# A change to a kernel

A Trainium2 kernel in Tile for eight cores. Each change is traced through the code before it is run; then its result is given, and at the end why.

## The inputs

From the reference program:

~~~python
kernel_name = 'mk_xattn_seq_d2_seqx_r4_a4f9e6'
~~~

The reference program's inputs, by name, type and shape, before any split over the cores:

~~~text
x: bfloat16 [2, 1024, 256]
ctx_1024: bfloat16 [2, 77, 256]
L0_xattn_Wq: bfloat16 [256, 256]
L0_xattn_bq: bfloat16 [256]
L0_xattn_Wk: bfloat16 [256, 256]
L0_xattn_bk: bfloat16 [256]
L0_xattn_Wv: bfloat16 [256, 256]
L0_xattn_bv: bfloat16 [256]
L1_xattn_sa_in_w: bfloat16 [768, 256]
L1_xattn_sa_in_b: bfloat16 [768]
L1_xattn_sa_out_w: bfloat16 [256, 256]
L1_xattn_sa_out_b: bfloat16 [256]
L1_xattn_ln1_g: bfloat16 [256]
L1_xattn_ln1_b: bfloat16 [256]
L1_xattn_cq_w: bfloat16 [256, 256]
L1_xattn_cq_b: bfloat16 [256]
L1_xattn_ck_w: bfloat16 [256, 256]
L1_xattn_ck_b: bfloat16 [256]
L1_xattn_cv_w: bfloat16 [256, 256]
L1_xattn_cv_b: bfloat16 [256]
L1_xattn_co_w: bfloat16 [256, 256]
L1_xattn_co_b: bfloat16 [256]
L1_xattn_ln2_g: bfloat16 [256]
L1_xattn_ln2_b: bfloat16 [256]
L1_xattn_w1: bfloat16 [1024, 256]
L1_xattn_b1: bfloat16 [1024]
L1_xattn_w2: bfloat16 [256, 1024]
L1_xattn_b2: bfloat16 [256]
L1_xattn_ln3_g: bfloat16 [256]
L1_xattn_ln3_b: bfloat16 [256]
~~~

## The kernel

This version passes the check below. Parts that the changes do not touch are left out, as marked.

~~~python
import functools
from concourse import mybir, bass
from concourse.masks import make_identity
from concourse.libnrt import (
    TRN2_NUM_CORES_PER_NODE,
    PhysicalAddress,
    get_dma_mask_from_physical,
    logical_to_physical_core_id,
)
from concourse.kernels.custom_comms.operand import DstId, remote_transfer
F32 = mybir.dt.float32
BF = mybir.dt.bfloat16
# ... lines 13 to 15 left out
AX = mybir.AxisListType
EN = mybir.EngineType
NODE = TRN2_NUM_CORES_PER_NODE
KC = 77
# ... lines 20 to 27 left out
def exchange_plan(node_id_4):
    phys_of = [logical_to_physical_core_id(lg, node_id_4, trn_type="TRN2") for lg in range(NODE)]
    progs = {}
    for lg, ps in enumerate(phys_of):
# ... lines 32 to 34 left out
        for x in (1, 2, 3):
# ... lines 36 to 41 left out
            writes.append((x - 1, pd, engines))
        progs[ps] = writes
    return progs
def kernel(tc, ins, outs):
    nc = tc.nc
    with (
        tc.sbuf_pool(name="cst", bufs=1) as cst,
        tc.sbuf_pool(name="pp", bufs=3) as pp,
        tc.sbuf_pool(name="sm", bufs=2) as sm,
# ... lines 51 to 53 left out
    ):
        xr = cst.tile([128, 2, 3, 528], BF, name="xr")
        every = cst.tile([128, 2, 8, 256], BF, name="every")
        with tc.collective(replica_groups=[list(range(8))], shared_outs=[xr[:], every[:]], sems=4) as cc:
            body(tc, nc, ins, outs, cst, pp, sm, psS, psO, psM, xr, every, cc)
def body(tc, nc, ins, outs, cst, pp, sm, psS, psO, psM, xr, every, cc):
    L0 = lambda n: ins["L0_xattn_" + n]
    L1 = lambda n: ins["L1_xattn_" + n]
    mtile = lambda shape, dt, nm: psM.tile(shape, dt, name=nm, tag="M")
    s2tile = lambda shape, dt, nm: psS.tile(shape, dt, name=nm, tag="S")
    otile = lambda: psO.tile([128, 16, 17], F32, name="O", tag="O")
# ... lines 65 to 68 left out
    x_sb = cst.tile([128, 2, 256], BF, name="x_sb")
    wq_n = cst.tile([128, 2, 256], BF, name="wq_n")
    ctx_sb = cst.tile([KC, 256], BF, name="ctx_sb")
# ... lines 72 to 78 left out
    nc.sync.dma_start(out=x_sb[:], in_=ins["x"][0].rearrange("(t p) d -> p t d", p=128))
# ... lines 80 to 97 left out
    b1r = cst.tile([4, 2, 128], BF, name="b1r")
    for i, ap in enumerate((L1("cq_b"), L1("ck_b"), sab[512:768], L1("ln2_g"), L1("ln2_b"), L1("ln3_g"), L1("ln3_b"))):
        nc.sync.dma_start(out=vB_[2 * i:2 * i + 2, :], in_=two(ap))
    for r, n in ((RSO, "sa_out_b"), (RCV, "cv_b"), (RCO, "co_b"), (RB2, "b2")):
        nc.sync.dma_start(out=rows[:, r, 0:256], in_=row1(L1(n)))
    nc.sync.dma_start(out=b1r[:], in_=L1("b1").rearrange("(f k m) -> k f m", f=2, k=4))
    sel4 = cst.tile([4, 4, 128], BF, name="sel4")
    dum = cst.tile([1, 1], F32, name="dum")
    nc.vector.memset(dum[:], 0.0)
    ident = cst.tile([128, 128], BF, name="ident")
    make_identity(nc, ident[:])
    wqM = cst.tile([128, 2, 2, 2, 128], BF, name="wqM")
    saT = cst.tile([128, 2, 768], BF, name="saT")
    cqT = cst.tile([128, 2, 256], BF, name="cqT")
    nc.vector.memset(wqM[:].bitcast(U32), 0)
    nc.vector.memset(rows[:, RZ, :], 0.0)
    nc.vector.memset(rows[:, RONE, :], 1.0)
    ones_c = cst.tile([128, 1], BF, name="ones_c")
    nc.vector.memset(ones_c[:], 1.0)
    vA0 = cst.tile([KC, 16, 17], BF, name="vA0")
    nc.vector.memset(vA0[:, :, 16:17], 1.0)
    kv = [cst.tile([128, 528], BF, name=f"kv{t}") for t in range(2)]
    kT_v = lambda ap: ap[:, 0:256].rearrange("p (h n) -> p h n", h=2)
    vA_v = lambda ap: ap[:, 256:528].rearrange("p (h e) -> p h e", e=17)
    for t in range(2):
        nc.vector.memset(vA_v(kv[t][:])[:, :, 16:17], 1.0)
    vA1 = cst.tile([KC, 16, 17], BF, name="vA1")
    nc.vector.memset(vA1[:, :, 16:17], 1.0)
    neghalf = cst.tile([128, 1], F32, name="neghalf")
    ebase = cst.tile([128, 1], F32, name="ebase")
    nc.vector.memset(neghalf[:], -0.5)
    nc.vector.memset(ebase[:], 1.2840254166877414)
    nc.gpsimd.dma_start(out=rows[:, RBV, 0:256], in_=row1(L0("bv")))
    nc.gpsimd.dma_start(out=vL_[4:6, :], in_=two(L1("ln1_g")))
    nc.gpsimd.dma_start(out=vL_[6:8, :], in_=two(L1("ln1_b")))
    nc.gpsimd.dma_start(out=vL_[0:4, :], in_=two(sab[0:512]))
    unpad = lambda ap: ap.rearrange("p (h e) -> p h e", e=16)
    par = lambda ap, e: ap.rearrange("p a (j e d) -> p a j e d", e=2, d=16)[:, :, :, e, :]
    with tc.manual_schedule(engines={EN.PE, EN.Activation, EN.DVE}):
        nc.scalar.activation(dum[:], dum[:], AF.Exp)
        nc.vector.tensor_copy(sel4[:], ident[0:4, 0:4].unsqueeze(2).to_broadcast([4, 4, 128]))
        mE = cst.tile([128, 2], F32, name="mE")
        m32 = cst.tile([128, 4], F32, name="m32")
        m8 = cst.tile([128, 8], F32, name="m8")
        nc.vector.reduce_sum(mE[:], ident[:].rearrange("p (j e d) -> p e j d", e=2, d=16), axis=AX.XY)
        nc.vector.reduce_sum(m8[:], ident[:].rearrange("p (j d) -> p j d", j=8), axis=AX.X)
        nc.vector.reduce_sum(m32[:], ident[:].rearrange("p (j d) -> p j d", j=4), axis=AX.X)
        xT = cst.tile([128, 2, 2, 128], BF, name="xT")
        px = mtile([128, 2, 2, 128], BF, "px")
        for t in range(2):
            for c in range(2):
                nc.tensor.transpose(px[:, t, c, :], x_sb[:, t, c * 128:(c + 1) * 128], ident[:])
# ... lines 150 to 154 left out
        pvec = mtile([128, 4], BF, "pvec")
        nc.tensor.transpose(pvec[:], vA_[:], ident[0:4, 0:4])
        pc = mtile([128, 2, 128], BF, "pc")
        for c in range(2):
            nc.tensor.transpose(pc[:, c, 0:KC], ctx_sb[:, c * 128:(c + 1) * 128], ident[0:KC, 0:KC])
# ... lines 160 to 162 left out
        nc.vector.tensor_tensor(out=colQ[:], in0=colA[:, 0].unsqueeze(2).to_broadcast([128, 2, 2]),
                                in1=mE[:].unsqueeze(1).to_broadcast([128, 2, 2]), op=ALU.mult)
        ctxT = cst.tile([128, 2, KC], BF, name="ctxT")
        nc.scalar.copy(ctxT[:], pc[:, :, 0:KC])
# ... lines 167 to 171 left out
        def addcol(out, ps, cols, act):
            n = out.shape[1]
            if act:
                for g in range(n):
                    nc.scalar.activation(out[:, g, :], ps[:, g, :], AF.Identity, bias=cols[:, g:g + 1])
            else:
                nc.vector.tensor_tensor(out=out, in0=ps, in1=cols.unsqueeze(2).to_broadcast([128, n, out.shape[2]]), op=ALU.add)
# ... lines 179 to 181 left out
        kT0 = cst.tile([128, 2, KC], BF, name="kT0")
        pqs = [s2tile([128, 4, 128], F32, "pq") for t in range(2)]
        qproj(pqs[0], wqM, lambda c: xT[:, 0, c, :])
        addcol(q4(qT0[0]), pqs[0][:], flat(colQ[:]), False)
        pk = mtile([128, 2, KC], F32, "pk")
        for hf in range(2):
# ... lines 188 to 192 left out
        def scores(S, np_, kT, q, jp):
            for hf in range(2):
                for b in range(2):
                    c0 = b * 512 + hf * 256
                    r = slice(64 * jp + 32 * b, 64 * jp + 32 * b + 32)
                    nc.tensor.matmul(S[0:np_, c0:c0 + 256], lhsT=kT[r, hf, :],
                                     rhs=q[r, hf, :, :].rearrange("p e n -> p (e n)"),
                                     start=True, stop=True, tile_position=(64 * jp + 32 * b, 0))
        def pvmm(O, Pm, np_, vA, jp, start, last):
            for hf in range(2):
                for b in range(2):
                    for e in range(2):
                        h = 8 * hf + 4 * jp + 2 * b + e
                        c0 = b * 512 + hf * 256 + e * 128
                        nc.tensor.matmul(O[:, h, :], lhsT=Pm[0:np_, c0:c0 + 128], rhs=vA[:, h, :],
                                         start=start, stop=start or (last and hf + b + e == 3))
        def expu(S, np_):
            Pm = pp.tile([128, 1024], BF, name="Pm")
            nc.scalar.activation(Pm[0:np_, :], S[0:np_, :], AF.Exp, scale=0.25)
            return Pm
        def step(gen, n=1):
            for _ in range(n):
                if next(gen, "end") == "end":
                    return False
            return True
        ckT = cst.tile([128, 2, 256], BF, name="ckT")
        cvT = cst.tile([128, 2, 256], BF, name="cvT")
        soT = cst.tile([128, 2, 256], BF, name="soT")
        coT = cst.tile([128, 2, 256], BF, name="coT")
        w1T = cst.tile([128, 2, 1024], BF, name="w1T")
# ... lines 223 to 229 stand in the diff
        cbB = cst.tile([128, 2, 256], F32, name="cbB")
        x1 = cst.tile([128, 2, 256], F32, name="x1")
        def evac(out, in_, act):
            (nc.scalar.copy if act else nc.vector.tensor_copy)(out, in_)
        def fill(mk, n, w=512):
            f = mk([128, 512], F32, "fill")
            for _ in range(n):
                nc.tensor.matmul(f[:, 0:w], lhsT=ident[:], rhs=sa_n[:, 0:2, :].rearrange("p a n -> p (a n)")[:, 0:w], start=True, stop=True)
        def prep_sa():
            for c in range(2):
                pt = mtile([128, 6, 128], BF, "pt")
                for o in range(6):
                    nc.tensor.transpose(pt[:, o, :], sa_n[:, o, c * 128:(c + 1) * 128], ident[:])
                evac(saT[:, c, :], pt[:].rearrange("p a n -> p (a n)"), True)
                yield
            pvl = s2tile([128, 8], BF, "pvl")
            nc.tensor.transpose(pvl[:], vL_[:], ident[0:8, 0:8])
            nc.vector.tensor_copy(colL[:], pvl[:])
            yield
        def wT(nat, na, nd, out, act):
            k = max(1, 4 // na)
            for c0 in range(0, nd, k):
                kk = min(k, nd - c0)
                pt = mtile([128, kk, na, 128], BF, "pt")
                for c in range(kk):
                    for o in range(na):
                        nc.tensor.transpose(pt[:, c, o, :], nat[:, o, (c0 + c) * 128:(c0 + c + 1) * 128], ident[:])
                evac(out[:, c0:c0 + kk, :], pt[:].rearrange("p c a n -> p c (a n)"), act)
                yield
        def prep_a(act):
            yield from wT(cq_n, 2, 2, cqT, act)
            pvb = mtile([128, 14], BF, "pvecB")
# ... lines 262 to 268 stand in the diff
            for hf in range(2):
                for c in range(2):
                    nc.tensor.matmul(pk1[:, hf, :], lhsT=ckT[:, c, hf * 128:(hf + 1) * 128], rhs=ctxT[:, c, :], start=(c == 0), stop=(c == 1))
            nc.vector.tensor_tensor(out=kT1[:], in0=pk1[:], in1=colB[:, 2:4].unsqueeze(2).to_broadcast([128, 2, KC]), op=ALU.add)
            for hf in range(2):
                nc.gpsimd.tensor_tensor(out=bd[:, hf], in0=kT1[:, hf, :].unsqueeze(1).to_broadcast([128, 8, KC]),
                                        in1=m8[:].unsqueeze(2).to_broadcast([128, 8, KC]), op=ALU.mult)
            yield
            yield from wT(so_n, 2, 2, soT, act)
            pb = mtile([128, 256], F32, "prso")
            for c in range(2):
                nc.tensor.matmul(pb[:], lhsT=colBb[:, 4 + c:5 + c].to_broadcast([128, 128]), rhs=soT[:, c, :], start=(c == 0), stop=False)
            nc.tensor.matmul(pb[:], lhsT=rows[:, RONE, 0:128], rhs=rows[:, RSO, 0:256], start=False, stop=True)
            rsoB = cst.tile([128, 256], F32, name="rsoB")
            nc.vector.tensor_copy(rsoB[:], pb[:])
            yield
            pb = mtile([128, 2, 256], F32, "pbb")
            nc.tensor.matmul(pb[:, 0], lhsT=rows[:, RONE, 0:128], rhs=rows[:, RCO, 0:256], start=True, stop=True)
            nc.tensor.matmul(pb[:, 1], lhsT=rows[:, RONE, 0:128], rhs=rows[:, RB2, 0:256], start=True, stop=True)
            nc.vector.tensor_copy(cbB[:], pb[:])
            for t in range(2):
                nc.gpsimd.tensor_tensor(out=x1[:, t, :], in0=x1[:, t, :], in1=rsoB[:], op=ALU.add)
            yield
        def prep_b(act):
            yield from wT(cv_n, 2, 2, cvT, act)
            pv1 = mtile([KC, 256], F32, "pv1")
            for c in range(2):
                nc.tensor.matmul(pv1[:], lhsT=ctxT[:, c, :], rhs=cvT[:, c, :], start=(c == 0), stop=False)
            nc.tensor.matmul(pv1[:], lhsT=rows[:, RONE, 0:KC], rhs=rows[:, RCV, 0:256], start=False, stop=True)
            evac(vA1[:, :, 0:16], unpad(pv1[:]), act)
            yield
            yield from wT(co_n, 2, 2, coT, act)
        def prep_w():
            for c in range(2):
                for o0 in range(0, 8, 4):
                    pt = mtile([128, 4, 128], BF, "pt")
                    for o in range(4):
                        nc.tensor.transpose(pt[:, o, :], w1_n[:, o0 + o, c * 128:(c + 1) * 128], ident[:])
                    nc.vector.tensor_copy(w1T[:, c, o0 * 128:(o0 + 4) * 128], pt[:].rearrange("p a n -> p (a n)"))
                    yield
            yield from wT(w2_n, 2, 8, w2T, False)
        def prep_all():
            yield from prep_a(True)
            yield from prep_b(False)
            yield from prep_w()
        prep = prep_all()
# ... lines 315 to 318 left out
        def l0_S(i):
            t, jp = LU[i]
            Ss[i] = s2tile([128, 1024], F32, "S")
            scores(Ss[i], KC, kT0, qT0[t], jp)
        def l0_PV(i):
            t, jp = LU[i]
            pvmm(O0[t], Ps[i], KC, vA0, jp, True, False)
        l0_S(0)
        l0_S(1)
        Ps[0] = expu(Ss[0], KC)
        Ps[1] = expu(Ss[1], KC)
        pv = mtile([KC, 256], F32, "pv")
        nc.tensor.matmul(pv[:], lhsT=rows[:, RONE, 0:KC], rhs=rows[:, RBV, 0:256], start=True, stop=False)
        for c in range(2):
            nc.tensor.matmul(pv[:], lhsT=ctxT[:, c, :], rhs=wv[:, c, :], start=False, stop=(c == 1))
        nc.vector.tensor_copy(vA0[:, :, 0:16], unpad(pv[:]))
        l0_S(2)
        Ps[2] = expu(Ss[2], KC)
        l0_PV(0)
        l0_S(3)
        Ps[3] = expu(Ss[3], KC)
# ... lines 340 to 344 left out
        def recip(O, out):
            nc.vector.reciprocal(out, O[:, :, 16])
        def normalize(O, rc, out_ap):
            nc.vector.tensor_tensor(out=out_ap, in0=O[:, :, 0:16],
                                    in1=rc.unsqueeze(2).to_broadcast([128, 16, 16]), op=ALU.mult)
        def flag_a(sums):
            mx = sm.tile([128, 1], F32, name="mx")
            nc.vector.tensor_reduce(mx[:], sums, axis=AX.X, op=ALU.max)
            ind = sm.tile([128, 1], BF, name="ind")
            nc.vector.tensor_scalar(ind[:], mx[:], BIG, None, op0=ALU.is_gt)
            return ind
        def flag_b(ind, nm):
            pf = mtile([1, 1], F32, "pf")
            nc.tensor.matmul(pf[:], lhsT=ind[:], rhs=ones_c[:], start=True, stop=True)
            fl = cst.tile([1, 1], I32, name="fl_" + nm)
            nc.vector.tensor_copy(fl[:], pf[:])
            return fl
        def flag(sums, nm):
            return flag_b(flag_a(sums), nm)
        def load_flag(fl):
            return nc.values_load(fl[:], engines=[EN.PE, EN.DVE, EN.Pool, EN.SP, EN.Activation])
        def slow_attention(qsel, kTl, vAl, att):
            nk = len(kTl)
            kk = kTl[0].shape[2]
            halves = [range(k0, min(k0 + 4, nk)) for k0 in range(0, nk, 4)]
            for hf in range(2):
                with tc.For_i(0, 4, 1) as j:
                    for e in range(2):
                        qs = sm.tile([128, 128], BF, name="sl_q")
                        qsel(qs, hf, j, e)
                        Sl = []
                        m = sm.tile([128, 2], F32, name="sl_m")
                        for i, ks in enumerate(halves):
                            S = mtile([128, len(ks), kk], F32, "Sslow")
                            Sl.append(S)
                            for k in ks:
                                nc.tensor.matmul(S[:, k - ks[0], :], lhsT=qs[:], rhs=kTl[k][:, hf, :], start=True, stop=True)
                            nc.vector.tensor_reduce(m[:, i:i + 1], S[:], axis=AX.XY, op=ALU.max)
                        if len(halves) == 2:
                            nc.vector.tensor_tensor(out=m[:, 0:1], in0=m[:, 0:1], in1=m[:, 1:2], op=ALU.max)
                        d = sm.tile([128, nk, kk], F32, name="sl_d", tag="sl_d")
                        for i, ks in enumerate(halves):
                            nc.vector.tensor_scalar(d[:, ks[0]:ks[-1] + 1], Sl[i][:], m[:, 0:1], None, op0=ALU.subtract)
                        df = d[:].rearrange("p a b -> p (a b)")
                        Pq = sm.tile([128, nk, kk], BF, name="sl_p", tag="sl_p")
                        nc.gpsimd.tensor_tensor(out=Pq[:].rearrange("p a b -> p (a b)"), in0=ebase[:].to_broadcast([128, nk * kk]), in1=df, op=ALU.pow)
                        pt = mtile([128, nk, 128], BF, "sl_t")
                        for k in range(nk):
                            nc.tensor.transpose(pt[0:kk, k, :], Pq[:, k, :], ident[:])
                        PT = sm.tile([128, nk, 128], BF, name="sl_pt", tag="sl_pt")
                        nc.vector.tensor_copy(PT[0:kk], pt[0:kk])
                        po = mtile([128, 17], F32, "sl_o")
                        for k in range(nk):
                            nc.tensor.matmul(po[:], lhsT=PT[0:kk, k, :],
                                             rhs=vAl[k].rearrange("p (f a) d -> p f a d", f=8)[:, bass.ds(4 * hf + j, 1), e, :].rearrange("p f d -> p (f d)"),
                                             start=(k == 0), stop=(k == nk - 1))
                        rc = sm.tile([128, 1], F32, name="sl_rc")
                        nc.vector.reciprocal(rc[:], po[:, 16:17])
                        nc.vector.tensor_scalar(
                            att[:].rearrange("p (f a) d -> p f a d", f=8)[:, bass.ds(4 * hf + j, 1), e, :].rearrange("p f d -> p (f d)"),
                            po[:, 0:16], rc[:], None, op0=ALU.mult)
        def ln_bn(xin):
            st = sm.tile([128, 6], F32, name="st")
            nc.vector.bn_stats(st[:], xin)
            return st
        def ln_stats(xin):
            return ln_fin(ln_bn(xin))
        def ln_fin(st):
            ag = sm.tile([128, 2], F32, name="ag")
            nc.vector.bn_aggr(ag[:], st[:])
            rs = sm.tile([128, 1], F32, name="rs")
            ve = sm.tile([128, 1], F32, name="ve")
            nc.vector.tensor_scalar(ve[:], ag[:, 1:2], EPS, None, op0=ALU.add)
            nc.gpsimd.tensor_tensor(out=rs[:], in0=ve[:], in1=neghalf[:], op=ALU.pow)
            return ag, rs
        def ln_apply(xin, ag, rs):
            xh = sm.tile([128, 256], BF, name="xh")
            nc.vector.tensor_scalar(xh[:], xin, ag[:, 0:1], rs[:], op0=ALU.subtract, op1=ALU.mult)
            return xh
        def ln_transpose(mk, xh, gcol, bcol, outT, act_half):
            pts = [mk([128, 128], BF, "ptl") for c in range(2)] if act_half else [mk([128, 2, 128], BF, "ptl")]
            for c in range(2):
                nc.tensor.transpose(pts[c][:] if act_half else pts[0][:, c, :], xh[:, c * 128:(c + 1) * 128], ident[:])
            for c in range(2):
                src = pts[c][:] if act_half else pts[0][:, c, :]
                if c == 1 and act_half:
                    nc.scalar.activation(outT[:, c, :], src, AF.Identity, bias=bcol[:, c:c + 1], scale=gcol[:, c:c + 1])
                else:
                    nc.vector.tensor_scalar(outT[:, c, :], src, gcol[:, c:c + 1], bcol[:, c:c + 1], op0=ALU.mult, op1=ALU.add)
# ... lines 434 to 436 left out
        def l0_x1(t, att):
            nc.vector.tensor_tensor(out=x1[:, t, :], in0=att[:].rearrange("p h d -> p (h d)"), in1=x_sb[:, t, :], op=ALU.add)
            return ln_stats(x1[:, t, :])
        rcs = [cst.tile([128, 2, 16], F32, name=f"rcs0_{t}") for t in range(2)]
        atts = [cst.tile([128, 16, 16], F32, name=f"att0_{t}") for t in range(2)]
        fl = [None, None]
        lns = [None, None]
        def l0_norm(t):
            recip(O0[t], rcs[t][:, 0])
            normalize(O0[t], rcs[t][:, 0], atts[t][:])
        def l0_flag(t):
            nc.vector.tensor_copy(rcs[t][:, 1], O0[t][:, :, 16])
            return flag_a(rcs[t][:].rearrange("p a h -> p (a h)"))
        def l0_lt(t, xh, mk):
            for c in range(2):
                pt = mk([128, 128], BF, "ptl")
                nc.tensor.transpose(pt[:], xh[:, c * 128:(c + 1) * 128], ident[:])
                if c == 1 and t == 0:
                    nc.scalar.activation(xn1[t][:, c, :], pt[:], AF.Identity, bias=colL[:, 6 + c:7 + c], scale=colL[:, 4 + c:5 + c])
                else:
                    nc.vector.tensor_scalar(xn1[t][:, c, :], pt[:], colL[:, 4 + c:5 + c], colL[:, 6 + c:7 + c], op0=ALU.mult, op1=ALU.add)
        def l0_if(t):
            rv = load_flag(fl[t])
            with tc.If(rv > 0):
                att2 = sm.tile([128, 16, 16], F32, name="att2")
                slow_attention(lambda qs, hf, j, e: nc.vector.tensor_scalar(qs[:], q4(qT0[t])[:, 2 * hf + e, :], m32[:, bass.ds(j, 1)], None, op0=ALU.mult),
                               [kT0[:]], [vA0[:]], att2)
                ag, rs = l0_x1(t, att2)
                ln_transpose(mtile, ln_apply(x1[:, t, :], ag, rs), colL[:, 4:6], colL[:, 6:8], xn1[t], False)
        l0_norm(0)
        lns[0] = l0_x1(0, atts[0])
        l0_PV(3)
        step(psa)
        ind0 = l0_flag(0)
        step(prep, 2)
        xh0 = ln_apply(x1[:, 0, :], *lns[0])
        fl[0] = flag_b(ind0, "l0_0")
# ... lines 474 to 481 stand in the diff
                for slot, pd, eng in exchange_plan(arm.node_id_4 & 1)[arm.pa.phys]:
                    pa = PhysicalAddress.from_phys(pd)
                    trs.append(remote_transfer(
                        dst_ids=[DstId(rid=pa.rid, pnc=pa.pnc)], dma_engine_mask=eng, remote_sem=cc.sems[t].sem,
                        src=kv[t][:], dst=xr[:, t, slot, :]))
                cc.remote_dma_fused(trs)
            cc.wait_inc(cc.sems[t], 15, acquire=[xr[:, t]])
        class QKV:
            def __init__(self, t):
                self.t = t
                self.src = lambda c: xn1[t][:, c, :]
            def k(self):
                self.psk = mtile([128, 2, 128], F32, "pk")
                for hf in range(2):
                    for c in range(2):
                        nc.tensor.matmul(self.psk[:, hf, :], lhsT=saT[:, c, 256 + hf * 128:256 + (hf + 1) * 128], rhs=self.src(c), start=(c == 0), stop=(c == 1))
# ... lines 498 to 504 stand in the diff
                addcol(qb[t][:], psq[:], colL[:, 0:2], False)
            def qx(self, hf, nv):
                t = self.t
                for i in range(8):
                    if i < nv:
                        nc.vector.tensor_scalar(qM[t][:, hf, i, :], qb[t][:, hf, :], m8[:, i:i + 1], None, op0=ALU.mult)
                    else:
                        nc.scalar.mul(qM[t][:, hf, i, :], qb[t][:, hf, :], m8[:, i:i + 1])
            def v(self):
# ... lines 514 to 536 stand in the diff
        x3 = cst.tile([128, 2, 256], F32, name="x3")
        x2b = cst.tile([128, 2, 256], F32, name="x2b")
        x3b = cst.tile([128, 2, 256], F32, name="x3b")
        xn2 = [cst.tile([128, 2, 128], BF, name=f"xn2_{t}") for t in range(2)]
        q2 = [cst.tile([128, 2, 128], BF, name=f"q2_{t}") for t in range(2)]
        xn3 = [cst.tile([128, 2, 128], BF, name=f"xn3_{t}") for t in range(2)]
        yo = [cst.tile([128, 256], BF, name=f"yo_{t}") for t in range(2)]
        def outproj(mk, att, wTt, xin, xout, nf=0):
            af = att[:].rearrange("p h d -> p (h d)")
            pt = mk([128, 2, 128], BF, "pto")
            for c in range(2):
                nc.tensor.transpose(pt[:, c, :], af[:, c * 128:(c + 1) * 128], ident[:])
            aT = sm.tile([128, 2, 128], BF, name="aT")
            nc.vector.tensor_copy(aT[:], pt[:])
            yield
            py = mk([128, 256], F32, "py")
# ... lines 553 to 718 stand in the diff
            for f in range(8):
                nc.tensor.matmul(py[:], lhsT=hT[t][:, f, :], rhs=w2T[:, f, :], start=(f == 0), stop=(f == 7))
        def ffn3c(t, py):
            nc.vector.tensor_tensor(out=yo[t][:], in0=py[:], in1=x3b[:, t, :], op=ALU.add)
            cc.remote_dma_broadcast_einops(every[:, t], yo[t][:], remote_sem=cc.sems[2 + t], repeat="R p f -> S p R f")
            cc.wait_inc(cc.sems[2 + t], 16, acquire=[every[:, t]])
            of = outs[0].rearrange("b s d -> (b s) d").rearrange("(r t p) d -> p t r d", t=2, p=128)
            nc.sync.dma_start(out=of[:, t], in_=every[:, t])
        U = [(t, k, hf) for t in range(2) for k in (0, 2, 3, 4, 1, 5, 6, 7) for hf in range(2)]
        def S_of(i):
            t, k, hf = U[i]
            S = s2tile([128, 1024], F32, "S")
            for b in range(2):
                nc.tensor.matmul(S[:, 512 * b:512 * b + 512], lhsT=kTs[k][:, hf, :],
                                 rhs=qM[t][:, hf, 4 * b:4 * b + 4, :].rearrange("p i n -> p (i n)"), start=True, stop=True)
            return S
        S = {0: S_of(0)}
        P = {}
        posts = []
        def do_pv(i):
            t, k, hf = U[i]
            Pm = P.pop(i)
            for a in range(8):
                h = 8 * hf + a
# ... lines 743 to 761 stand in the diff
                zero_O(1)
# ... lines 763 to 797 stand in the diff
~~~

## The check

Each version is built for the chip and then run in the instruction-level simulator with its race detector on. The run must end, and the outputs must be finite and agree with the reference within bounds. A version can fail by a data race, a semaphore race, a deadlock, NaN or inf, wrong values, a read of memory that it has not written, or a refusal by the build. The simulator fills memory that was never written with NaN and refuses most reads of bytes that still belong to an earlier tile. Tile gives a tile its slot at its first write; tiles of one tag take their slots in the order in which the code first writes them, while other ready work may be reordered; a deadlock over slots is found when the kernel is built.

## Change 1, to the kernel above

~~~diff
--- before.py
+++ after.py
@@ -223,7 +223,6 @@
         w2T = cst.tile([128, 8, 256], BF, name="w2T")
         colL = cst.tile([128, 8], F32, name="colL")
         bd = cst.tile([128, 2, 8, KC], BF, name="bd")
-        colC = cst.tile([128, 2], F32, name="colC")
         colB = cst.tile([128, 14], F32, name="colB")
         colBb = cst.tile([128, 14], BF, name="colBb")
         kT1 = cst.tile([128, 2, KC], BF, name="kT1")
@@ -262,7 +261,6 @@
             nc.tensor.transpose(pvb[:], vB_[:], ident[0:14, 0:14])
             nc.vector.tensor_copy(colB[:], pvb[:])
             nc.vector.tensor_copy(colBb[:], pvb[:])
-            nc.vector.tensor_scalar(colC[:], colB[:, 0:2], -0.25, None, op0=ALU.mult)
             yield
             yield from wT(ck_n, 2, 2, ckT, act)
             pk1 = mtile([128, 2, KC], F32, "pk1")
@@ -474,8 +472,8 @@
         recip(O0[1], rcs[1][:, 0])
         l0_lt(0, xh0, s2tile)
         normalize(O0[1], rcs[1][:, 0], atts[1][:])
+        nc.vector.tensor_tensor(out=x1[:, 1, :], in0=atts[1][:].rearrange("p h d -> p (h d)"), in1=x_sb[:, 1, :], op=ALU.add)
         l0_if(0)
-        nc.vector.tensor_tensor(out=x1[:, 1, :], in0=atts[1][:].rearrange("p h d -> p (h d)"), in1=x_sb[:, 1, :], op=ALU.add)
         def send(t):
             for arm in tc.SwitchCoreId([EN.Pool], n=NODE if same else 4 * NODE):
                 trs = []
@@ -498,7 +496,7 @@
                 addcol(kT_v(kv[self.t][:]), self.psk[:], colL[:, 2:4], self.t == 0)
             def q(self):
                 t = self.t
-                psq = mtile([128, 2, 128], F32, "pq")
+                psq = (mtile if t else s2tile)([128, 2, 128], F32, "pq")
                 for hf in range(2):
                     for c in range(2):
                         nc.tensor.matmul(psq[:, hf, :], lhsT=saT[:, c, hf * 128:(hf + 1) * 128], rhs=self.src(c), start=(c == 0), stop=(c == 1))
@@ -514,23 +512,18 @@
                 psv = mtile([128, 256], F32, "pv")
                 for c in range(2):
                     nc.tensor.matmul(psv[:], lhsT=self.src(c), rhs=saT[:, c, 512:768], start=(c == 0), stop=(c == 1))
-                evac(vA_v(kv[self.t][:])[:, :, 0:16], unpad(psv[:]), self.t == 0)
+                evac(vA_v(kv[self.t][:])[:, :, 0:16], unpad(psv[:]), False)
                 send(self.t)
         O1 = [None, None]
         def zero_O(t):
             O1[t] = otile()
             nc.tensor.matmul(O1[t][:].rearrange("p h d -> p (h d)"), lhsT=rows[:, RZ, 0:128], rhs=rows[:, RZ, :], start=True, stop=False)
         p0 = QKV(0)
+        p0.k()
+        p0.v()
         p0.q()
-        p0.k()
         p0.qx(0, 6)
-        p0.v()
-        p0.qx(1, 6)
-        step(prep)
-        st1 = ln_bn(x1[:, 1, :])
-        lns[1] = ln_fin(st1)
-        ind1 = l0_flag(1)
-        zero_O(0)
+        lns[1] = ln_fin(ln_bn(x1[:, 1, :]))
         kTs = [kT_v(kv[t][:]) for t in range(2)] + [kT_v(xr[:, t, s, :]) for t in range(2) for s in range(3)]
         vAs = [vA_v(kv[t][:]) for t in range(2)] + [vA_v(xr[:, t, s, :]) for t in range(2) for s in range(3)]
         x2 = cst.tile([128, 2, 256], F32, name="x2")
@@ -553,166 +546,112 @@
             for c in range(2):
                 nc.tensor.matmul(py[:], lhsT=aT[:, c, :], rhs=wTt[:, c, :], start=(c == 0), stop=(c == 1))
             nc.vector.tensor_tensor(out=xout, in0=py[:], in1=xin, op=ALU.add)
-        def sa_tail(mk, t, sums, att, hold):
-            yield from outproj(mk, att, soT, x1[:, t, :], x2[:, t, :])
-            ag, rs = ln_stats(x2[:, t, :])
-            nc.gpsimd.tensor_tensor(out=x2b[:, t, :], in0=x2[:, t, :], in1=cbB[:, 0], op=ALU.add)
+        def tail(mk, t, att, wTt, xin, xout, xoutb, bias, lc, outT, sums, hold):
+            split = t == 1 and sums is not None
+            yield from outproj(mk, att, wTt, xin, xout)
+            ag, rs = ln_stats(xout)
+            nc.gpsimd.tensor_tensor(out=xoutb, in0=xout, in1=bias, op=ALU.add)
             if sums is not None:
                 ind = flag_a(sums)
             yield
             if sums is not None:
-                hold.append(flag_b(ind, f"sa_{t}"))
-            xh = ln_apply(x2[:, t, :], ag, rs)
-            yield
-            ln_transpose(mk, xh, colB[:, 6:8], colB[:, 8:10], xn2[t], t == 1 and sums is not None)
-            yield
+                hold.append(flag_b(ind, f"tail_{lc}_{t}"))
+            xh = ln_apply(xout, ag, rs)
+            yield
+            ln_transpose(mk, xh, colB[:, lc:lc + 2], colB[:, lc + 2:lc + 4], outT, split)
+            yield
+        def sa_tail(mk, t, att, sums, hold):
+            yield from tail(mk, t, att, soT, x1[:, t, :], x2[:, t, :], x2b[:, t, :], cbB[:, 0], 6, xn2[t], sums, hold)
+        def ca_tail(mk, t, att, sums, hold):
+            yield from tail(mk, t, att, coT, x2b[:, t, :], x3[:, t, :], x3b[:, t, :], cbB[:, 1], 10, xn3[t], sums, hold)
+        def attend(O):
+            sums = sm.tile([128, 2, 16], F32, name="sums")
+            recip(O, sums[:, 0])
+            att = sm.tile([128, 16, 16], BF, name="attb")
+            normalize(O, sums[:, 0], att[:])
+            nc.vector.tensor_copy(sums[:, 1], O[:, :, 16])
+            return att, sums[:].rearrange("p a h -> p (a h)")
         def post(t):
-            mk = mtile if t == 0 else s2tile
-            sums = sm.tile([128, 2, 16], F32, name="sums")
-            recip(O1[t], sums[:, 0])
-            att = sm.tile([128, 16, 16], BF, name="attb")
-            normalize(O1[t], sums[:, 0], att[:])
-            nc.vector.tensor_copy(sums[:, 1], O1[t][:, :, 16])
+            mk = mtile
+            att, sums = attend(O1[t])
             yield
             hold = []
-            yield from sa_tail(mk, t, sums[:].rearrange("p a h -> p (a h)"), att, hold)
+            yield from sa_tail(mk, t, att, sums, hold)
             rv = load_flag(hold[0])
             with tc.If(rv > 0):
                 att2 = sm.tile([128, 16, 16], BF, name="att2b", tag="attb")
                 slow_attention(lambda qs, hf, j, e: nc.vector.tensor_copy(qs[:], qM[t][:, hf].rearrange("p (j e) n -> p j e n", e=2)[:, bass.ds(j, 1), e, :].rearrange("p j n -> p (j n)")),
                                kTs, vAs, att2)
-                for _ in sa_tail(mtile, t, None, att2, None):
+                for _ in sa_tail(mtile, t, att2, None, None):
                     pass
-            P2 = sm.tile([128, 4, 4 * KC], BF, name="P2")
+            pss = [mk([128, 128], F32, "pq2") for _ in range(2)]
+            for hf in range(2):
+                for c in range(2):
+                    nc.tensor.matmul(pss[hf][:], lhsT=cqT[:, c, hf * 128:(hf + 1) * 128], rhs=xn2[t][:, c, :], start=(c == 0), stop=(c == 1))
+            for hf in range(2):
+                if t and hf:
+                    nc.scalar.activation(q2[t][:, hf, :], pss[hf][:], AF.Identity, bias=colB[:, hf:hf + 1])
+                else:
+                    nc.vector.tensor_scalar(q2[t][:, hf, :], pss[hf][:], colB[:, hf:hf + 1], None, op0=ALU.add)
+            yield
             O2 = otile()
-            def q2proj():
-                pss = [mk([128, 128], F32, "pq2") for _ in range(2)] if t else [mk([128, 2, 128], F32, "pq2")]
-                for hf in range(2):
-                    for c in range(2):
-                        nc.tensor.matmul(pss[hf][:] if t else pss[0][:, hf, :], lhsT=cqT[:, c, hf * 128:(hf + 1) * 128], rhs=xn2[t][:, c, :], start=(c == 0), stop=(c == 1))
-                for hf in range(2):
-                    src = pss[hf][:] if t else pss[0][:, hf, :]
-                    if t and hf:
-                        nc.scalar.activation(q2[t][:, hf, :], src, AF.Identity, bias=colC[:, hf:hf + 1], scale=-0.25)
-                    else:
-                        nc.vector.tensor_scalar(q2[t][:, hf, :], src, colB[:, hf:hf + 1], -0.25, op0=ALU.add, op1=ALU.mult)
-            def scm(S, q):
-                nc.tensor.matmul(S[:] if t == 0 else S, lhsT=q2[t][:, q // 2, :],
-                                 rhs=bd[:, q // 2, 4 * (q % 2):4 * (q % 2) + 4].rearrange("p h k -> p (h k)"), start=True, stop=True)
-            def mx(S):
-                m = sm.tile([128, 4], F32, name="m")
-                nc.vector.tensor_reduce(m[:], S[:].rearrange("p (h k) -> p h k", h=4), axis=AX.X, op=ALU.min)
-                return m
-            def sub(S, m):
-                d = sm.tile([128, 4, KC], F32, name="d")
-                nc.vector.tensor_tensor(out=d[:], in0=S[:].rearrange("p (h k) -> p h k", h=4),
-                                        in1=m[:].unsqueeze(2).to_broadcast([128, 4, KC]), op=ALU.subtract)
-                return d
-            def ex(q, d):
-                nc.scalar.activation(P2[:, q, :], d[:].rearrange("p h k -> p (h k)"), AF.Exp, scale=-1.0)
-            def exh(q, S, m):
+            S2, P2 = {}, {}
+            def sc(q):
+                S2[q] = (s2tile if t and q == 2 else mk)([KC, 512], F32, "S2")
                 for j in range(4):
-                    nc.scalar.activation(P2[:, q, j * KC:(j + 1) * KC], S[:, j * KC:(j + 1) * KC], AF.Exp, scale=-1.0, bias=m[:, j:j + 1])
-            def tr(q):
-                pt = mk([KC, 4, 128], BF, "ptp") if t == 0 else mtile([KC, 4, 128], BF, "ptp")
-                for j in range(4):
-                    nc.tensor.transpose(pt[:, j, :], P2[:, q, j * KC:(j + 1) * KC], ident[:])
-                PT = sm.tile([KC, 4, 128], BF, name="PT")
-                nc.vector.tensor_copy(PT[:], pt[:])
-                return PT
-            def pvh(q, PT):
+                    nc.tensor.matmul(S2[q][:, j * 128:(j + 1) * 128], lhsT=bd[:, q // 2, 4 * (q % 2) + j, :], rhs=q2[t][:, q // 2, :], start=True, stop=True)
+            def ex(q):
+                P2[q] = sm.tile([KC, 512], BF, name="P2")
+                nc.scalar.activation(P2[q][:], S2[q][:], AF.Exp, scale=0.25)
+            def pvh(q):
                 for j in range(4):
                     h = 4 * q + j
-                    nc.tensor.matmul(O2[:, h, :], lhsT=PT[:, j, :], rhs=vA1[:, h, :], start=True, stop=True)
-            if t == 0:
-                d = {}
-                def sc(q):
-                    S = mk([128, 4 * KC], F32, "S2")
-                    scm(S, q)
-                    d[q] = sub(S, mx(S))
-                q2proj()
-                yield
-                sc(0)
-                yield
-                sc(1)
-                yield
-                ex(0, d[0])
-                sc(2)
-                yield
-                ex(1, d[1])
-                p0 = tr(0)
-                sc(3)
-                yield
-                ex(2, d[2])
-                p1 = tr(1)
-                pvh(0, p0)
-                yield
-                ex(3, d[3])
-                p2 = tr(2)
-                pvh(1, p1)
-                yield
-                p3 = tr(3)
-                pvh(2, p2)
-                yield
-                pvh(3, p3)
-            else:
-                q2proj()
-                yield
-                Sq = [(s2tile if q < 2 else mtile)([128, 4 * KC], F32, "S2")[:] for q in range(4)]
-                for q in range(4):
-                    scm(Sq[q], q)
-                def grp(q):
-                    m = mx(Sq[q])
-                    if q % 2 == 0:
-                        exh(q, Sq[q], m)
-                    else:
-                        ex(q, sub(Sq[q], m))
-                def tr1(q):
-                    pt = s2tile([KC, 4, 128], BF, "ptp")
-                    for j in range(4):
-                        nc.tensor.transpose(pt[:, j, :], P2[:, q, j * KC:(j + 1) * KC], ident[:])
-                    PT = sm.tile([KC, 4, 128], BF, name="PT")
-                    evac(PT[:], pt[:], q in (1, 2))
-                    return PT
-                grp(0)
-                grp(1)
-                pa = tr1(0)
-                grp(2)
-                pb = tr1(1)
-                pvh(0, pa)
-                grp(3)
-                pa = tr1(2)
-                pvh(1, pb)
-                pb = tr1(3)
-                pvh(2, pa)
-                pvh(3, pb)
+                    nc.tensor.matmul(O2[:, h, :], lhsT=P2[q][:, j * 128:(j + 1) * 128], rhs=vA1[:, h, :], start=True, stop=True)
+            sc(0)
+            sc(1)
+            yield
+            ex(0)
+            yield
+            pvh(0)
+            sc(2)
+            ex(1)
+            yield
+            pvh(1)
+            sc(3)
+            ex(2)
+            yield
+            pvh(2)
+            ex(3)
+            yield
+            pvh(3)
+            if t:
                 nc.scalar.activation(dum[:], dum[:], AF.Gelu)
-            rc2 = sm.tile([128, 16], F32, name="rc2")
-            recip(O2, rc2[:])
-            att = sm.tile([128, 16, 16], BF, name="attb")
-            normalize(O2, rc2[:], att[:])
-            yield
-            yield from outproj(mk, att, coT, x2b[:, t, :], x3[:, t, :])
-            ag, rs = ln_stats(x3[:, t, :])
-            nc.gpsimd.tensor_tensor(out=x3b[:, t, :], in0=x3[:, t, :], in1=cbB[:, 1], op=ALU.add)
-            yield
-            xh = ln_apply(x3[:, t, :], ag, rs)
-            yield
-            ln_transpose(mk, xh, colB[:, 10:12], colB[:, 12:14], xn3[t], t == 1)
+            yield
+            att, sums = attend(O2)
+            yield
+            hold = []
+            yield from ca_tail(mk, t, att, sums, hold)
+            rv = load_flag(hold[0])
+            with tc.If(rv > 0):
+                att2 = sm.tile([128, 16, 16], BF, name="att2b", tag="attb")
+                slow_attention(lambda qs, hf, j, e: nc.vector.tensor_scalar(qs[:], q2[t][:, hf, :], m8[:].rearrange("p (j e) -> p j e", e=2)[:, bass.ds(j, 1), e], None, op0=ALU.mult),
+                               [kT1[:]], [vA1[:]], att2)
+                for _ in ca_tail(mtile, t, att2, None, None):
+                    pass
             yield
         hT = [cst.tile([128, 8, 128], BF, name=f"hT_{t}") for t in range(2)]
         def ffn0(mk):
-            phs = [mk([128, 512], F32, "ph") for _ in range(2)]
+            ph = mk([128, 2, 512], F32, "ph")
             for f2 in range(2):
-                nc.tensor.matmul(phs[f2][:], lhsT=b1r[:, f2, :], rhs=sel4[:].rearrange("p a n -> p (a n)"), start=True, stop=False)
-            return phs
-        def ffn1(t, phs):
-            for f in range(8):
+                nc.tensor.matmul(ph[:, f2, :], lhsT=b1r[:, f2, :], rhs=sel4[:].rearrange("p a n -> p (a n)"), start=True, stop=False)
+            return [ph[:, 0, :], ph[:, 1, :]]
+        def ffn1(t, phs, f2):
+            for f in range(4 * f2, 4 * f2 + 4):
                 for c in range(2):
                     nc.tensor.matmul(phs[f // 4][:, (f % 4) * 128:(f % 4 + 1) * 128], lhsT=w1T[:, c, f * 128:(f + 1) * 128], rhs=xn3[t][:, c, :], start=False, stop=(c == 1 and f % 4 == 3))
         def ffn2(t, phs):
             for f2 in range(2):
-                nc.scalar.activation(hT[t][:, 4 * f2:4 * f2 + 4, :].rearrange("p a n -> p (a n)"), phs[f2][:], AF.Gelu)
+                nc.scalar.activation(hT[t][:, 4 * f2:4 * f2 + 4, :].rearrange("p a n -> p (a n)"), phs[f2], AF.Gelu)
         def ffn3a(mk):
             return mk([128, 256], F32, "pyf")
         def ffn3b(t, py):
@@ -743,19 +682,23 @@
                 nc.tensor.matmul(O1[t][:, h, :], lhsT=Pm[:, a * 128:(a + 1) * 128], rhs=vAs[k][:, h, :],
                                  start=False, stop=(i in (15, 31) and a == 7))
         p1 = QKV(1)
-        for i in range(32):
-            if i == 1:
-                xh1 = ln_apply(x1[:, 1, :], *lns[1])
-                fl[1] = flag_b(ind1, "l0_1")
+        xh1 = ln_apply(x1[:, 1, :], *lns[1])
+        P[0] = expu(S.pop(0), 128)
+        l0_lt(1, xh1, mtile)
+        ind1 = l0_flag(1)
+        p0.qx(1, 6)
+        S[1] = S_of(1)
+        P[1] = expu(S.pop(1), 128)
+        fl[1] = flag_b(ind1, "l0_1")
+        l0_if(1)
+        p1.k()
+        p1.v()
+        p1.q()
+        zero_O(0)
+        do_pv(0)
+        for i in range(2, 32):
             if i == 2:
-                l0_lt(1, xh1, mtile)
-            if i == 3:
-                l0_if(1)
-                p1.k()
-            if i == 4:
-                p1.v()
-            if i == 5:
-                p1.q()
+                S[2] = S_of(2)
             if i in (6, 7):
                 p1.qx(i - 6, 8)
             if i == 15:
@@ -763,35 +706,38 @@
             if i + 1 < 32:
                 S[i + 1] = S_of(i + 1)
             P[i] = expu(S.pop(i), 128)
-            if i >= 1:
-                do_pv(i - 1)
-                if i - 1 == 15:
-                    posts.append(post(0))
+            do_pv(i - 1)
+            if i - 1 == 15:
+                posts.append(post(0))
             if posts:
-                step(posts[0], 2 if i >= 22 else 1)
-            elif i > 3:
+                step(posts[0])
+            else:
                 step(prep, 2 if i in (8, 10, 12, 14) else 1)
-        do_pv(31)
         while step(prep):
             pass
+        do_pv(31)
+        p1 = post(1)
+        step(p1)
         while step(posts[0]):
             pass
-        p1 = post(1)
         step(p1)
-        ph0 = ffn0(mtile)
-        ffn1(0, ph0)
+        ph0 = ffn0(s2tile)
+        step(p1)
+        ffn1(0, ph0, 0)
+        ffn1(0, ph0, 1)
+        step(p1, 9)
         ffn2(0, ph0)
-        nc.scalar.activation(dum[:], dum[:], AF.Exp)
-        step(p1, 2)
+        step(p1)
         py0 = ffn3a(mtile)
         ffn3b(0, py0)
-        step(p1, 2)
+        step(p1)
         ffn3c(0, py0)
         while step(p1):
             pass
-        ph1 = ffn0(mtile)
-        ffn1(1, ph1)
+        ph1 = ffn0(s2tile)
+        ffn1(1, ph1, 0)
+        ffn1(1, ph1, 1)
         ffn2(1, ph1)
-        py1 = ffn3a(s2tile)
+        py1 = ffn3a(mtile)
         ffn3b(1, py1)
         ffn3c(1, py1)
~~~

### Trace

1. The hunks, in order.
 - (a) Tile `colC` and its write go.
 - (b) The `x1[:, 1, :]` add moves ahead of `l0_if(0)`.
 - (c) In `QKV.q`, the `psq` of t=0 moves from tag M to tag S.
 - (d) The `vA_v(kv[...])` evacuation is always on DVE. p0 runs as k, v, q, qx(0), and a `step(prep)`, the t=1 flag and `zero_O(0)` leave this place.
 - (e) One `tail` serves `sa_tail` and `ca_tail`, and `attend` is new. Cross attention becomes transposed scores with unshifted exp, plus a flagged slow path.
 - (f) `ffn0` takes one [128,2,512] F32 tile; `ffn1` takes `f2`.
 - (g) Units 0 and 1 and the t=1 head are peeled out of the loop. The endgame interleaves `post(1)` with the ffn.

2. (a) Does a reader of `colC` remain? Its one printed reader was `bias=colC[:, hf:hf + 1], scale=-0.25`, which is removed. q2 now adds `colB[:, hf:hf + 1]` with no factor, and 0.25 returns in `scale=0.25` of `ex`. Sign and scale agree.

3. (b) Does `l0_if(0)` touch x1 half 1 or `atts[1]`? It calls `l0_x1(0, att2)`, which writes `x1[:, 0, :]` only. `ln_bn(x1[:, 1, :])` comes after the add. `recip` and `normalize` of O0[1] stand above it, so atts[1] is written.

4. (b), (g) `prep_a` also adds rsoB into both x1 halves. Could it run before the t=1 statistics, or before `l0_if(1)` rewrites x1? Counting yields: cq 1, pvb 2, ck 3, kT1/bd 4, so 5, rsoB 6, pbb and the x1 add 7. Printed `step(prep, 2)` gives 2. The loop gives 3 at i=2, 4 at i=3, 5 at i=4, 6 at i=5 and 7 at i=6. `l0_if(1)` stands before the loop, so the add comes later and once.

5. Does prep finish before `post(0)`? The rest is cv 8, pv1 9, co 10, four of w1 to 14 and four of w2 to 18. i=7 reaches 8, i=8 reaches 10, i=9 11, i=10 13, i=11 14, i=12 16, i=13 17 and i=14 18. `post(0)` starts at i=16, so cqT, bd, kT1, vA1, coT and cbB are written under those names before its reads.

6. (c) Slots of tag S: psq is read by `addcol(qb[t][:], psq[:], ...)` directly, so it frees before S_of(0) needs a turn. [128,2,128] F32 is 1 KiB and S tiles are 4 KiB, so it fits.

7. (d), (g) Does each score read written operands? S_of(0) has hf=0 and reads qM[0][:,0], filled by `p0.qx(0, 6)`: masks 0-5 on DVE, 6 and 7 on ScalarE. S_of(1) has hf=1 and follows `p0.qx(1, 6)`. U[2] is k=2, which reads xr after the `acquire=[xr[:, t]]` of send(0). U[8] is k=1, kv[1], written by `p1.k()` and `p1.v()` before the loop. t=1 begins at U[16], after p1.qx at i=6 and 7.

8. Loop by hand. Before it, P0 and P1 exist and do_pv(0) frees P0. At i=2: S2, S3, P2, do_pv(1). At i=16: S17, P16, do_pv(15), then post(0) is appended. At i=31: no new S, P31, do_pv(30); do_pv(31) follows. At most two S tiles and two or three Pm tiles are live, and `pp` has bufs=3. Each unit gets one do_pv.

9. O slots: `zero_O(0)` follows `l0_flag(1)`, the last reader of O0[1], and O0[0]'s flag is earlier. zero_O(1) at i=15 needs a second slot, and both O0 tiles are released by then. O2 of t=0 comes after `attend(O1[0])`; O2 of t=1 comes after `attend(O1[1])` and after post(0) ends. The pool's size is in a left-out line, but no more than two O tiles are live at once, as with O0[0] and O0[1].

10. (e) Tag M: two pss tiles are live, then S2[0] and S2[1]. Could a third M tile be asked for before one is released? After `sc(1)` comes `ex(0)`, then `sc(2)`; `ex(1)` precedes `sc(3)`. Between those yields the main loop makes only S tiles, since prep is finished. For t=0 every reuse has its reader earlier in program order.

11. t=1, interleaved with the ffn. p1 step 1 is attend; step 2 transposes the attention; ph0 takes an S slot; step 3 is the projection. `step(p1, 9)` runs 4 to 12, among them sc(2) with `s2tile`. S31 has been read, so ph0 and S2[2] fill two slots and `ex(2)` frees one; no further S tile is asked for before `ffn2(0, ph0)`. Step 13 is attend(O2). py0 then holds one M slot while step 14 writes `pto` in another, and ffn3c reads py0. Only then do `py`, `pf` and the second If come.

12. sm slots: p1's att is written before the ca-If of post(0) writes `att2b`, both tag attb with bufs=2. post(0)'s own att was last read by its outproj transposes, at step 14 of its 18 (post(0) reached 16 by i=31). So `att2b` gets that slot and p1's att keeps the other. `sums` goes the same way: post(0)'s was read by flag_a at its step 15.

13. Do the shapes of the new attention fit? `lhsT=bd[:, q // 2, 4 * (q % 2) + j, :]` is [128,77] and rhs is [128,128], so the output is [77,128]. Four of them fill [77,512] F32, which is 2 KiB, one bank. h=4q+j equals 8·(q//2)+4·(q%2)+j, the mask's head. `lhsT=P2[q]` slice is [77,128] and vA1[:, h, :] is [77,17]. Column 16 is set to 1.0 by memset, so sums are formed. Several `start=True` matmuls share a bank; as the Trainium skill's PSUM page states, first_mm clears bits and not data, and none accumulates later.

14. The slow path: mask column 2j+e of m8, with vAl head 2(4hf+j)+e = 8hf+2j+e. kT1[:] has shape[2]=77 and nk=1, so one half only. `ebase` is e^0.25, matching scale 0.25. The scalar `m8[...][:, bass.ds(j, 1), e]` is [128,1] F32 in SBUF. `ca_tail(mtile, t, att2, None, None)` rewrites x3 from an unchanged x2b. Flag names `tail_6_0`, `tail_10_0` and so on are distinct.

15. Does dropping the maximum endanger the values? `attend` places both reciprocal and sum under `flag_a`, so a large or tiny sum takes the shifted path. BIG is in a left-out line.

16. (f) ph is 4 KiB, two banks, in tag S of the same size; each 512-column half is one bank. The bias matmul with start=True covers 512 columns, and ffn1 adds with start=False over f 0-3 and 4-7. xn3[t] is final after the ca-If. x3b comes from Pool, and Tile orders its DVE reader.

17. Weighing: no step left a fault open. The riskiest new access is S2[2] of t=1 in tag S beside ph0, closed by `P[i] = expu(S.pop(i), 128)` having read S31 earlier and by `ex(2)` before any later S tile. Next is the unshifted exp, closed by `flag_a(sums)`. The forecast is a pass, with some doubt for the left-out pool sizes.

Verdict before the run: it passes the check (chance of passing: 84 in 100).

### Result

The version produced NaN or inf.

~~~text
concourse.bass_interp.WorkerFailure: Worker process crashed during simulation: 1 (exit code 1), 4 (exit code 1)
Worker 1 raised bass_rust.NonfiniteError: dt.float32@S2_2332_set:[[512, 77], [1, 512]]_acted has 1 nonfinite elements, 0.002536525974025974%
(The other workers' errors are in this exception's `raised`, and on stderr.)
~~~

## Trying a fix

The message names a float32 view of an `S2` tile, 77 by 512, after an activation: 1 of 39424 elements is nonfinite, which is the printed 0.0025 percent. The only activation that reads `S2` is in `ex(q)`, `AF.Exp, scale=0.25`. Change 1 removed the shift by the row's extreme there, so a score above about 355 gives exp above 88.7, past float32. The run stops at that instruction; `flag_a` in `ca_tail`, which would choose `slow_attention`, comes later. A repair has to keep exp and the reciprocal finite while every limited row still raises the flag. Limiting `S2` in place does so without a new tile. `BIG` is left out, so this flag's threshold is capped at 1e30. `expu` is also unshifted, but the passing kernel already runs it on the same scores.

~~~diff
--- before.py
+++ after.py
@@ -346,9 +346,9 @@
             nc.vector.tensor_tensor(out=out_ap, in0=O[:, :, 0:16],
                                     in1=rc.unsqueeze(2).to_broadcast([128, 16, 16]), op=ALU.mult)
-        def flag_a(sums):
+        def flag_a(sums, big=BIG):
             mx = sm.tile([128, 1], F32, name="mx")
             nc.vector.tensor_reduce(mx[:], sums, axis=AX.X, op=ALU.max)
             ind = sm.tile([128, 1], BF, name="ind")
-            nc.vector.tensor_scalar(ind[:], mx[:], BIG, None, op0=ALU.is_gt)
+            nc.vector.tensor_scalar(ind[:], mx[:], big, None, op0=ALU.is_gt)
             return ind
         def flag_b(ind, nm):
@@ -553,5 +553,5 @@
             nc.gpsimd.tensor_tensor(out=xoutb, in0=xout, in1=bias, op=ALU.add)
             if sums is not None:
-                ind = flag_a(sums)
+                ind = flag_a(sums, min(BIG, 1e30) if lc == 10 else BIG)
             yield
             if sums is not None:
@@ -603,4 +603,5 @@
             def ex(q):
                 P2[q] = sm.tile([KC, 512], BF, name="P2")
+                nc.vector.tensor_scalar(S2[q][:], S2[q][:], 300.0, -320.0, op0=ALU.min, op1=ALU.max)
                 nc.scalar.activation(P2[q][:], S2[q][:], AF.Exp, scale=0.25)
             def pvh(q):
~~~

Exponents now lie between -80 and 75. One value at the upper limit gives about 3.7e32, over 1e30, and 77 of them stay near 3e34. A row wholly at the lower limit has a reciprocal near 7e32, also over 1e30. Either raises the flag, and the slow path rewrites `x3`. No slot is added. The new risk is that the slow path of cross attention now really executes on at least workers 1 and 4, where a hidden fault could show. Chance of passing: 80 in 100.

The patched version passed the check.

The run confirms that bounded scores remove the nonfinite value and that the fallback's results pass; it was not run on a chip. The patch cures the fault and keeps the transposed scores and the flag, at the price of one more DVE pass between each `S2` and its exp. "at least workers 1 and 4": worker 4's error is not printed, so only worker 1 is shown to overflow there. `BIG` stands in a left-out line, so the run does not show whether the cap of 1e30 was needed. Not every limited row raises the flag, as the try asks: a row with some scores below -320 but a sum above 1e-30 stays on the fast path. That is harmless, since 77 terms of exp(-80) add up to about 1.4e-33.

## Why change 1 failed

The deciding rule comes from the check: NaN or infinity in an activation's result fails, even if a later branch would replace it. `flag_a(sums)` acts only after the exponential. Before the change, `mx` took the minimum of the negated scores, and `sub` or the bias of `exh` removed it, so every argument of the exponential was at most 0.

On a chip (not run), by the printed code, the flag should still repair the result: an infinite sum exceeds any finite `BIG`, so the `tc.If(rv > 0)` path recomputes the attention with a shift, and `ca_tail` rewrites `x3`, `x3b` and `xn3` before `ffn1` reads `xn3` and `ffn3c` reads `x3b`.

The trace in hindsight. Step 15 went wrong. It asked whether dropping the maximum endangers the values and closed on "`attend` places both reciprocal and sum under `flag_a`". That settles the final value only; the element-wise `Exp` had already run. Step 17 repeated the closure. The printed code gave the warning: the removed `nc.vector.tensor_reduce(m[:], ..., op=ALU.min)` with `sub` or the bias of `exh` bounded the argument for every row, and the new `tensor_scalar` for `q2` and `scale=0.25` keep no bound. Building a slow path at this stage itself allows for sums out of range. Step 2 checked sign and scale correctly but did not ask what the minus sign with the minimum had served. Steps 13 and 14, on the shapes and on the slow path's masks and heads, hold: the patched version keeps both and passes.

To carry over. When a change replaces a max-shifted softmax by a plain `Exp` with a flagged fallback, check the size of the exponent's argument itself, because a checker of intermediates fails at the overflow before the flag can act.
